# A change to a kernel

A Trainium2 kernel in raw Bass. Each change is traced through the code before it is run; then its result is given, and at the end why.

## The inputs

From the reference program:

~~~python
kernel_name = 'mk_gnn_resnorm_d2_gnn_r8_6a9ec3'
~~~

The reference program's inputs, by name, type and shape:

~~~text
x: float32 [6250, 128]
src: int32 [100000]
dst: int32 [100000]
edge_attr_2: float32 [100000, 2]
edge_attr_8: float32 [100000, 8]
L0_gnn_Wq: float32 [128, 128]
L0_gnn_bq: float32 [128]
L0_gnn_Wk: float32 [128, 128]
L0_gnn_bk: float32 [128]
L0_gnn_Wv: float32 [128, 128]
L0_gnn_bv: float32 [128]
L0_gnn_Wo: float32 [128, 128]
L0_gnn_bo: float32 [128]
L1_gnn_eW1: float32 [258, 128]
L1_gnn_eb1: float32 [128]
L1_gnn_eW2: float32 [128, 128]
L1_gnn_eb2: float32 [128]
L1_gnn_nW1: float32 [256, 128]
L1_gnn_nb1: float32 [128]
L1_gnn_nW2: float32 [128, 128]
L1_gnn_nb2: float32 [128]
~~~

## The kernel

This version passes the check below. Parts that the changes do not touch are left out, as marked.

~~~python
from contextlib import ExitStack
import concourse.bass as bass
from concourse import mybir
ALU = mybir.AluOpType
ACT = mybir.ActivationFunctionType
AX_X = mybir.AxisListType.X
F32 = mybir.dt.float32
BF16 = mybir.dt.bfloat16
I32 = mybir.dt.int32
P = 128
N = 6250
E = 100000
F = 128
H = 8
D = F // H
NW = -(-N // P)
NP = NW * P
LAST = N - (NW - 1) * P
ET = 784
LASTE = E - (P - 1) * ET
G = 4
NT = -(-(E // P + NW) // (2 * G)) * 2 * G
SLOTS = NT * P
PAIRS = NT // (2 * G)
R = 16
C_ATTR, C_DST, C_SL, C_ID = 8, 10, 11, 12
WC = NW + 1
NOSLOT = float(1 << 27)
CHUNKS = P // H
CT = NT // CHUNKS
LINE = CT * P
ACC = 4
AROWS = NP + P
ZC = 10
BIG = float(2 ** 100)
EPS = 1e-5
MARK = 1.1
# ... lines 38 to 43 stand in the diff
    return [stack.enter_context(nc.semaphore(n)) for n in names.split()]
class Epoch(ExitStack):
    def __init__(self):
        super().__init__()
        self.taken = []
    def enter_context(self, context):
        got = super().enter_context(context)
        self.taken.append(got)
        return got
def wait_count(eng, sem, count):
    if not isinstance(count, int) or count > 0:
        eng.wait_ge(sem, count)
def constants(c):
    nc, k = c.nc, c.stack
    sb = lambda n, s, d: k.enter_context(nc.sbuf_tensor(n, s, d))
    c.iota = sb("iota", [P, P], F32)
    c.iotab = sb("iota_by_tile", [P, P, PG], BF16)
    c.ident = sb("ident", [P, P], F32)
    c.identb = sb("identb", [P, P], BF16)
    c.tri = sb("tri", [P, P], BF16)
    c.ones = sb("ones", [P, P], BF16)
    c.win = {"src": sb("win_src", [1, NT], I32)}
    c.trash = sb("trash_row", [P, 1], F32)
    c.mark = sb("lane_mark", [P, 1], F32)
    c.unmark = sb("lane_unmark", [P, 1], F32)
    c.two = sb("two_marks", [P, G], F32)
    (s_set, s_lane) = semaphores(nc, c.sems, "const_set lane_number")
    with ExitStack() as t:
        ii = t.enter_context(nc.sbuf_tensor("iota_int", [P, P], I32))
        li = t.enter_context(nc.sbuf_tensor("lane_int", [P, 1], I32))
        lf = t.enter_context(nc.sbuf_tensor("lane_float", [P, 1], F32))
        with nc.Block() as block:
            @block.gpsimd
            def _(pool):
# ... lines 78 to 101 left out
def split_table(c, name):
    nc = c.nc
    s_part, s_rest = semaphores(nc, c.sems, f"{name}_part {name}_rest")
# ... lines 105 to 118 left out
def load_edges(c, a, e):
    nc = c.nc
    s_def, s_ids, s_win, s_lane = semaphores(nc, c.sems, "defaults_set ids_in window_of lane_of")
    c.s_rfill, c.s_azero = semaphores(nc, c.stack, "records_filled sums_zeroed")
    s_zero, s_rcopy = semaphores(nc, c.sems, "fill_zeroed record_parts")
    e.s_in, e.s_tail = semaphores(nc, c.stack, "edges_in tails_set")
# ... lines 125 to 172 left out
def each_pair(eng, step, lead=0, lag=0):
# ... lines 174 to 176 left out
    with eng.Fori(2, IT // 2 - 2) as i:
        for b in range(2):
            step(i, b)
    for i in range(IT // 2 - 2, IT // 2 + lag):
        for b in range(2):
            step(i, b)
def pair_at(i, b, by):
    n = b + by
    at = i + n // 2
    return at, n % 2, not isinstance(at, int) or 0 <= at < IT // 2
def count_nodes(c, e):
    nc = c.nc
    s_win, s_lane, s_mm, s_step, s_turn, s_past, s_row, s_cnt, s_pre = semaphores(
        nc, c.sems, "count_windows count_lanes counted base_step ends_turned tile_past tile_windows "
        "node_counts nodes_before")
    s_z, s_f, s_io, s_rec = semaphores(nc, c.sems, "zero_set float_masks tile_iota record_attrs")
    with ExitStack() as t:
# ... lines 194 to 214 left out
        with nc.Block() as block:
# ... lines 216 to 237 left out
            def _(dve):
# ... lines 239 to 249 left out
                dve.wait_ge(s_mm, IT + 1)
# ... lines 251 to 259 left out
                dve.wait_ge(s_turn, 1)
                dve.wait_ge(s_z, 3)
                step(dve.tensor_copy(endc[0:NW, :], ps_e[0:NW, 0:1]))
                dve.wait_ge(s_io, 2)
                dve.tensor_scalar(past[:, :], tio[:, :], endc[:, 0:1], None, ALU.is_ge).then_inc(s_past, 1)
                for j in range(2):
                    dve.wait_ge(s_row, j + 1)
                    dve.tensor_scalar(c.win["src"][0:1, j * HT:(j + 1) * HT], ps_w[j][0:1, 0:HT], float(NW - 1), None,
                                      ALU.min)
            @block.tensor
            def _(pe):
                pe.wait_ge(s_z, 1)
                pe.wait_ge(s_f, 2)
                pe.matmul(ps_c[:, 0:WC], c.ones[:, :], zero[:, 0:WC], start=True, stop=False)
                def count(i, b):
                    g = 2 * i + b
                    pe.wait_ge(s_win, g + 1)
                    pe.wait_ge(s_lane, g + 1)
                    for k in range(PG):
                        ins = pe.matmul(ps_c[:, 0:WC], ohl[:, b, :, k], ohw[:, b, :, k],
                                        start=False, stop=False, skip_group_check=True)
                    ins.then_inc(s_mm, 1)
                each_pair(pe, count)
                pe.matmul(ps_c[:, 0:WC], c.ones[:, :], zero[:, 0:WC], start=False, stop=True).then_inc(s_mm, 1)
                pe.wait_ge(s_cnt, 1)
                pe.matmul(ps_n[:, 0:NW], onef[:, :], hist[:, :], start=True, stop=True)
                pe.matmul(ps_n[:, 256:256 + NW], trif[:, :], hist[:, :], start=True, stop=True).then_inc(s_pre, 1)
                pe.wait_ge(s_step, 4)
                pe.transpose(ps_e[0:NW, 0:P], ends[:, :], c.ident[:, :]).then_inc(s_turn, 1)
                for j in range(2):
                    pe.wait_ge(s_past, 1)
                    pe.matmul(ps_w[j][:, 0:HT], c.ones[:, :], past[:, j * HT:(j + 1) * HT],
                              start=True, stop=True).then_inc(s_row, 1)
def place_and_project(c, e, a):
    nc = c.nc
    names = ("place_onehot_n place_onehot_w place_turned place_onehot_t place_gram place_earlier place_table_kept "
# ... lines 296 to 302 stand in the diff
    with ExitStack() as t:
        sb = lambda n, s, d: t.enter_context(nc.sbuf_tensor(n, s, d))
        ohl = sb("place_oh", [P, 2, P, PG], BF16)
        ohw = sb("place_ohw", [P, 2, WC, PG], BF16)
        lt = sb("place_oh_t", [P, PG, P], BF16)
        ltf = sb("place_oh_tf", [P, 2, PG, P], F32)
        gm = sb("place_earlier", [P, 2, PG, P], BF16)
        kept = sb("place_table", [P, 2, PG + 1, WC], F32)
        own = sb("place_masked", [P, PG, WC], F32)
        slot = sb("slot", [P, PG], F32)
        sloti = sb("sloti", [P, PG], I32)
        tile = sb("slot_tile_16", [P, PG], I32)
        mul = sb("slot_mul", [P, PG], I32)
        chunk = sb("slot_chunk_i", [P, PG], I32)
        lane = sb("slot_lane_f", [P, PG], F32)
        line = sb("slot_line_f", [P, PG], F32)
        idx = sb("row_idx", [P, 2, PG], I32)
        out = sb("rec_out", [P, 2, PG, R], F32)
        w = sb("w_qkv", [P, 3 * F], F32)
        bias = sb("b_qkv", [1, 3 * F], F32)
        one = sb("one_row", [1, P], F32)
        xt = sb("xt", [P, P], F32)
        kt = sb("k_rows", [P, F], F32)
        qv = sb("qv_rows", [P, 2 * F], F32)
        qp = sb("qv_parts", [P, 3, 2 * F], BF16)
        qr = sb("qv_rests", [P, 2, 2 * F], F32)
        pst = t.enter_context(nc.psum_tensor("ps_place_t", [P, PG * P], BF16))
        psg = t.enter_context(nc.psum_tensor("ps_gram", [P, PG * P], F32))
        pss = [t.enter_context(nc.psum_tensor(f"ps_slots{b}", [P, 512], F32)) for b in range(2)]
        pstab = t.enter_context(nc.psum_tensor("ps_table", [P, 512], F32))
        psx = t.enter_context(nc.psum_tensor("ps_qkv", [P, 512], F32))
        slots = [pss[b][:, 0:PG * WC].rearrange("p (k w) -> p k w", w=WC) for b in range(2)]
        with nc.Block() as block:
            @block.sync
            def _(sp):
# ... lines 338 to 343 left out
                def store(win):
                    sp.wait_ge(s_k, win + 1)
# ... lines 346 to 356 left out
            def _(dve):
# ... lines 358 to 387 left out
                def tables(win):
                    dve.wait_ge(s_qp, 3 * win + 3)
                    dve.sem_inc(s_ptab, 1)
                    dve.tensor_copy(c.tab[:, :, bass.ds(win * F, F)], qp[:, :, 0:F])
                    dve.tensor_copy(c.vtab[:, :, bass.ds(win * F, F)], qp[:, :, F:2 * F])
                def finish(i, b):
                    g = 2 * i + b
                    win = i if b == 1 else None
                    dve.wait_ge(s_slots, g + 1)
                    dve.tensor_tensor(own[:, :, :], slots[b], ohw[:, b].rearrange("p w k -> p k w"), ALU.mult).then_inc(s_msk, 1)
                    if win is not None:
                        part(win, 0)
                    dve.wait_ge(s_msk, g + 1)
                    dve.tensor_reduce(slot[:, :], own[:, :, :], AX_X, ALU.add).then_inc(s_red, 1)
                    if win is not None:
                        rest(win, 0)
                    dve.wait_ge(s_red, g + 1)
                    dve.tensor_copy(sloti[:, :], slot[:, :]).then_inc(s_int, 1)
                    dve.wait_ge(s_int, g + 1)
                    dve.tensor_scalar(tile[:, :], sloti[:, :], 7, 4, ALU.arith_shift_right,
                                      ALU.logical_shift_left).then_inc(s_tile, 1)
                    if win is not None:
                        part(win, 1)
                    dve.wait_ge(s_tile, g + 1)
                    dve.tensor_scalar(mul[:, :], tile[:, :], 1261.0, None, ALU.mult).then_inc(s_mul, 1)
                    dve.scalar_tensor_tensor(out=lane[:, :], in0=tile[:, :], scalar=-float(P // CHUNKS), in1=slot[:, :],
                                             op0=ALU.mult, op1=ALU.add).then_inc(s_lane, 1)
                    if win is not None:
                        rest(win, 1)
                    dve.wait_ge(s_mul, g + 1)
                    dve.tensor_scalar(chunk[:, :], mul[:, :], 20, None, ALU.arith_shift_right).then_inc(s_chunk, 1)
                    dve.wait_ge(s_lane, g + 1)
                    dve.scalar_tensor_tensor(out=line[:, :], in0=lane[:, :], scalar=float(NT), in1=tile[:, :],
                                             op0=ALU.mult, op1=ALU.add).then_inc(s_line, 1)
                    if win is not None:
# ... lines 423 to 429 stand in the diff
                    if win is not None:
                        tables(win)
                def step(i, b):
                    for by, work in ((1, earlier), (2, nodes), (0, finish), (2, windows)):
                        at, half, there = pair_at(i, b, by)
                        if there:
                            work(at, half)
                each_pair(dve, step, lead=1)
            @block.scalar
            def _(act):
                for acc in c.acc_dram:
                    rows = acc.rearrange("(p r) f -> p (r f)", p=P)
                    for j in range(AROWS // P // ZC):
                        act.dma_start(rows[:, j * ZC * F:(j + 1) * ZC * F], c.fill[:, :]).then_inc(c.s_azero, 16)
                def keep(i, b):
                    g = 2 * i + b
                    wait_count(act, s_slots, g - 1)
                    act.wait_ge(s_hist, g + 1)
                    act.activation(kept[:, b].rearrange("p k w -> p (k w)"), pstab[:, 0:(PG + 1) * WC],
                                   ACT.Copy).then_inc(s_tab, 1)
                def turned(i, b):
                    g = 2 * i + b
                    act.wait_ge(s_tr, g + 1)
                    wait_count(act, s_gram, g)
                    wait_count(act, s_slots, g - 1)
                    act.activation(lt[:, :, :].rearrange("p k n -> p (k n)"), pst[:, :], ACT.Copy).then_inc(s_lt, 1)
                    act.activation(ltf[:, b].rearrange("p k n -> p (k n)"), pst[:, :], ACT.Copy).then_inc(s_lt, 1)
                def window(win):
                    act.wait_ge(s_mm, win + 1)
                    wait_count(act, s_qp, 3 * win)
                    act.activation(qv[:, 0:F], psx[:, 0:F], ACT.Copy, scale=0.25)
                    act.activation(qv[:, F:2 * F], psx[:, 2 * F:3 * F], ACT.Copy).then_inc(s_qv, 1)
                    wait_count(act, s_kout, 16 * win)
                    act.activation(kt[:, :], psx[:, F:2 * F], ACT.Copy).then_inc(s_k, 1)
                def step(i, b):
# ... lines 465 to 467 left out
                    if b == 0 and (not isinstance(i, int) or 0 <= i < NW):
# ... lines 469 to 474 left out
            def _(pe):
                pe.wait_ge(s_w, 96)
                pe.wait_ge(s_one, 1)
                def project(win):
                    pe.wait_ge(s_x, 16 * win + 16)
                    wait_count(pe, s_qv, win)
                    wait_count(pe, s_k, win)
# ... lines 482 to 497 left out
                def count(i, b):
                    g = 2 * i + b
                    table = pstab[:, 0:(PG + 1) * WC].rearrange("p (k w) -> p k w", w=WC)
                    before = e.start[:, :] if isinstance(g, int) and g == 0 else kept[:, 1 - b, PG, :]
# ... lines 502 to 507 left out
                                        ohw[:, b, :, k].unsqueeze(1).to_broadcast([P, PG - k, WC]),
                                        start=False, stop=True, skip_group_check=True)
                    ins.then_inc(s_hist, 1)
                def slots_of(i, b):
                    g = 2 * i + b
                    pe.wait_ge(s_gm, g + 1)
                    pe.wait_ge(s_tab, g + 1)
                    pe.wait_ge(s_lt, 2 * g + 2)
                    wait_count(pe, s_msk, g - 1)
                    for k in range(PG):
                        pe.matmul(slots[b][:, k, :], ltf[:, b, k, :], kept[:, b, k, :], start=True, stop=False)
                        ins = pe.matmul(slots[b][:, k, :], gm[:, b, k, :], ohw[:, b, :, k], start=False, stop=True)
                    ins.then_inc(s_slots, 1)
                def step(i, b):
                    here = pair_at(i, b, 0)[2]
                    ahead, half, any_ahead = pair_at(i, b, 1)
                    later, later_half, any_later = pair_at(i, b, 2)
                    if here:
                        slots_of(i, b)
                    if any_ahead:
                        count(ahead, half)
                        gram(ahead, half)
                    if b == 0 and here:
                        project(i)
                    if any_later:
                        turn(later, later_half)
                each_pair(pe, step, lead=1)
            @block.gpsimd
            def _(pool):
                pool.memset(one[:, :], 1.0).then_inc(s_one, 1)
                pool.wait_ge(c.s_rfill, 16 * (NT // RF))
                def send(i, b):
                    g = 2 * i + b
                    pool.wait_ge(s_rec, g + 1)
# ... lines 542 to 553 stand in the diff
    for g in range(-lead, rings * RING):
        step(g, g % RING)
    with eng.Fori(rings, groups // RING - 1) as i:
        for r in range(RING):
            step(RING * i + r, r)
    for g in range(groups - RING, groups + lag):
        step(g, g % RING)
def group_at(g, r, by, groups=NG):
    there = not isinstance(g, int) or 0 <= g + by < groups
# ... lines 563 to 568 stand in the diff
def lane_onehot(dve, c, t0, n, out):
    return dve.tensor_tensor(out, c.iotab[:, :, 0:n], c.lane[:, bass.ds(t0, n)].unsqueeze(1).to_broadcast([P, P, n]),
                             ALU.is_equal)
def load_records(c):
    nc = c.nc
    (s_r,) = semaphores(nc, c.sems, "records_in")
    with nc.Block() as block:
        @block.vector
        def _(dve):
            dve.wait_ge(s_r, 16)
            dve.tensor_copy(c.lane[:, :], c.rec[:, :, C_SL])
        @block.sync
        def _(sp):
            sp.dma_start(c.rec[:, :, :].rearrange("p t r -> p (t r)"), c.rec_dram[:, :]).then_inc(s_r, 16)
            sp.wait_ge(s_r, 16)
def score(c):
    nc = c.nc
    names = ("sc_onehot sc_turned sc_onehot_t sc_q sc_index sc_prod sc_dot sc_score sc_line sc_kept sc_ids sc_ids_t "
             "sc_ids_kept sc_ids_shift sc_steps")
# ... lines 588 to 594 stand in the diff
    with ExitStack() as t:
        sb = lambda n, s, d: t.enter_context(nc.sbuf_tensor(n, s, d))
        oh = sb("sc_oh", [P, 2, P, SG], BF16)
        oht = sb("sc_oht", [P, 2, SG, P], BF16)
        idx = sb("sc_idx", [P, RING, SG], I32)
        kg = sb("sc_k", [P, RING, SG * F], F32)
        prod = sb("sc_prods", [P, SG * F], F32)
        dot = sb("sc_dots", [P, SG, H], F32)
        block_sc = sb("sc_block", [P, 2, P], F32)
        block_id = sb("sc_block_ids", [P, 2, P], F32)
        psq = [t.enter_context(nc.psum_tensor(f"ps_q{b}", [P, 1024], F32)) for b in range(2)]
        pst = t.enter_context(nc.psum_tensor("ps_oht", [P, 1024], BF16))
        psl = t.enter_context(nc.psum_tensor("ps_line", [P, 512], F32))
        psi = t.enter_context(nc.psum_tensor("ps_ids", [P, 512], F32))
        with nc.Block() as block:
            @block.gpsimd
            def _(pool):
                pool.memset(c.idt[:, 0:1], -5.0).then_inc(s_init, 1)
                def gather(g, r):
                    pool.wait_ge(s_idx, g + 1)
# ... lines 615 to 620 stand in the diff
                each_group(pool, gather, groups=NS)
            @block.vector
            def _(dve):
                dve.wait_ge(s_init, 1)
                def index(g, r):
                    dve.tensor_copy(idx[:, r, :], c.rec[:, bass.ds(g * SG, SG), C_DST]).then_inc(s_idx, 1)
                def one_hots(g, r):
                    wait_count(dve, s_tr, g - 1)
                    lane_onehot(dve, c, g * SG, SG, oh[:, r % 2]).then_inc(s_oh, 1)
                def ids(g, r):
                    if r % 2 == 0:
                        wait_count(dve, s_idt, g - 2)
                        dve.tensor_copy(block_id[:, r // 2].rearrange("p (c h) -> p c h", h=H),
                                        c.rec[:, bass.ds(g * SG, CHUNKS), C_ID].unsqueeze(2).to_broadcast([P, CHUNKS, H])
                                        ).then_inc(s_ids, 2)
                flat = dot[:, :, :].rearrange("p k h -> p (k h)")
                def product(g, r):
                    dve.wait_ge(s_q, g + 1)
                    dve.wait_ge(s_k[r], ring_count(g, r, 16 * SG))
                    dve.tensor_tensor(prod[:, :], psq[r % 2][:, :], kg[:, r, :], ALU.mult).then_inc(s_prod, 1)
                def dots(g, r):
                    dve.wait_ge(s_prod, g + 1)
                    dve.tensor_reduce(flat, prod[:, :].rearrange("p (j d) -> p j d", d=D), AX_X,
                                      ALU.add).then_inc(s_dot, 1)
                def add_mask(g, r):
                    dve.wait_ge(s_dot, g + 1)
                    if r % 2 == 0:
                        wait_count(dve, s_line, g - 2)
                    dve.tensor_tensor(block_sc[:, r // 2, r % 2 * GH:(r % 2 + 1) * GH].rearrange("p (k h) -> p k h", h=H),
                                      dot[:, :, :], c.rec[:, bass.ds(g * SG, SG), 0:H], ALU.add).then_inc(s_sc, 1)
                def breaks(g, r):
                    if r % 2 == 0:
                        return
                    dve.wait_ge(s_idk, g + 1)
                    if isinstance(g, int) and g == 1:
                        dve.tensor_copy(c.first_id[:, :], c.idt[:, 1:2])
                    dve.tensor_tensor(c.pen[:, bass.ds((g - 1) * GH, P)], c.idt[:, 1:P + 1], c.idt[:, 0:P],
                                      ALU.not_equal).then_inc(s_steps, 2)
                def step(g, r):
                    for by, work in ((0, product), (3, index), (3, one_hots), (0, dots), (0, ids), (-2, breaks),
                                     (0, add_mask)):
                        at, slot, there = group_at(g, r, by, NS)
                        if there:
                            work(at, slot)
                each_group(dve, step, lead=3, lag=2, rings=2, groups=NS)
            @block.scalar
            def _(act):
                def one_hots(g, r):
                    act.wait_ge(s_tr, g + 1)
                    wait_count(act, s_q, g - 1)
                    act.activation(oht[:, r % 2].rearrange("p k n -> p (k n)"), pst[:, :], ACT.Copy).then_inc(s_oht, 1)
                def lines(g, r):
                    if r % 2 == 0:
                        return
                    act.wait_ge(s_line, g + 1)
                    act.activation(c.sc[:, bass.ds((g - 1) * GH, P)], psl[:, 0:P], ACT.Copy).then_inc(s_kept, 2)
                    act.wait_ge(s_idt, g + 1)
                    wait_count(act, s_steps, g - 1)
                    if not (isinstance(g, int) and g == 1):
# ... lines 680 to 682 left out
                def step(g, r):
                    for by, work in ((2, one_hots), (-1, lines)):
                        at, slot, there = group_at(g, r, by, NS)
                        if there:
                            work(at, slot)
                each_group(act, step, lead=2, lag=1, rings=2, groups=NS)
            @block.tensor
            def _(pe):
                def turn(g, r):
                    pe.wait_ge(s_oh, g + 1)
                    wait_count(pe, s_oht, g)
                    for k in range(SG):
                        ins = pe.transpose(pst[:, k * P:(k + 1) * P], oh[:, r % 2, :, k], c.identb[:, :])
                    ins.then_inc(s_tr, 1)
                def queries(g, r):
# ... lines 698 to 701 left out
                    for k in range(SG):
# ... lines 703 to 715 left out
                def step(g, r):
                    for by, work in ((2, turn), (1, queries), (-1, lines)):
                        at, slot, there = group_at(g, r, by, NS)
                        if there:
                            work(at, slot)
                each_group(pe, step, lead=2, lag=1, rings=2, groups=NS)
def softmax(c):
    nc = c.nc
    names = ("sm_step sm_masks sm_cols sm_shifted sm_heads sm_spread sm_less sm_exp sm_sum")
    (s_step, s_mask, s_col, s_shift, s_head, s_spread, s_less, s_exp, s_sum) = semaphores(
        nc, c.sems, names)
    QUARTERS = 4
    QL = LINE // QUARTERS
    with ExitStack() as t:
# ... lines 730 to 749 left out
        with nc.Block() as block:
            @block.vector
            def _(dve):
# ... lines 753 to 771 left out
                dve.sem_inc(s_col, 1)
# ... lines 773 to 782 left out
                dve.sem_inc(s_col, 1)
# ... lines 784 to 787 left out
                def carried(n, at, neutral, along, back, op0, op1):
                    step(dve.tensor_scalar(cols[:, 0:CHUNKS], by_chunk[:, :], at, None, ALU.mult))
                    dve.sem_inc(s_col, 1)
# ... lines 791 to 798 left out
                    dve.sem_inc(s_spread, 1)
# ... lines 800 to 846 left out
def weigh(c):
# ... lines 848 to 850 left out
    (s_oh, s_tr, s_oht, s_v, s_dst, s_away, s_row, s_same, s_con, s_mrg, s_first, s_pick, s_idx, s_out) = semaphores(
        nc, c.sems, names)
    s_sent = semaphores(nc, c.stack, "we_sent0 we_sent1 we_sent2 we_sent3")
    s_turn, s_added, s_pad = semaphores(nc, c.sems, "we_scatter_turn we_sum_free we_padded")
    s_inv, s_weight, s_first_turned, s_kept = semaphores(
        nc, c.sems, "we_inverse we_weight we_first_turned we_weight_kept")
# ... lines 857 to 859 left out
    with ExitStack() as t:
# ... lines 861 to 865 left out
        dst = sb("we_dsts", [P, RING, G], F32)
        away = sb("we_aways", [P, RING, G], F32)
        first = sb("we_firsts", [P, 2, G], F32)
        pick = sb("we_picks", [P, 2, G], F32)
        idx = sb("we_idx", [P, RING, G], I32)
        con = sb("we_rows", [P, 2, G, F + 1], F32)
        rows = sb("we_merged_rows", [P, RING, G, F + 1], F32)
# ... lines 873 to 878 left out
        with nc.Block() as block:
            @block.gpsimd
            def _(pool):
                def scatter(g, r):
                    pool.wait_ge(s_out, g + 1)
                    pool.wait_ge(s_idx, g + 1)
                    pool.sem_inc(s_turn, 1)
                    for k in range(G):
                        wait_count(pool, s_sent[k], 16 * g)
                        pool.sem_inc(s_added, 1)
                        pool.indirect_dma_start(c.acc_dram[k][:, :], bass.IndirectOffsetOnAxis(ap=idx[:, r, k:k + 1], axis=0),
                                                rows[:, r, k, 0:F], None, compute_op=ALU.add).then_inc(s_sent[k], 16)
                each_group(pool, scatter)
                for k in range(G):
                    pool.wait_ge(s_sent[k], 16 * NG)
            @block.vector
            def _(dve):
                dve.tensor_copy(con[:, :, :, F], c.mark[:, 0:1].unsqueeze(2).to_broadcast([P, 2, G])).then_inc(s_pad, 1)
                def inverse(g, r):
                    if r == 0:
                        cols = bass.ds(g * GH, P)
                        dve.reciprocal(total[:, cols], total[:, cols]).then_inc(s_inv, RING)
                def divide(g, r):
                    if r == 0:
                        cols = bass.ds(g * GH, P)
                        dve.wait_ge(s_inv, g + RING)
                        wait_count(dve, s_kept, g)
                        dve.tensor_tensor(share[:, :], c.sc[:, cols], total[:, cols], ALU.mult).then_inc(s_weight, RING)
                def front(g, r):
# ... lines 908 to 910 left out
                    wait_count(dve, s_same, g - RING + 1)
                    dve.tensor_copy(dst[:, r, :], rec[:, :, C_DST]).then_inc(s_dst, 1)
                    wait_count(dve, s_pick, g - RING + 1)
# ... lines 914 to 921 left out
                def weighed(g, r):
                    b = r % 2
                    dve.wait_ge(s_v, g + 1)
                    dve.wait_ge(s_kept, g - r + RING)
# ... lines 926 to 939 left out
                def index(g, r):
                    b = r % 2
                    dve.wait_ge(s_pick, g + 1)
                    for k in range(G):
                        wait_count(dve, s_sent[k], 16 * (g - RING + 1))
                    dve.tensor_scalar(idx[:, r, :], pick[:, b, :], c.trash[:, 0:1], None, ALU.add).then_inc(s_idx, 1)
                def step(g, r):
                    for by, work in ((-2, test), (-1, alike), (-2, choose), (2, front), (-2, index), (-1, weighed),
                                     (3, divide), (4, inverse)):
                        at, slot, there = group_at(g, r, by)
                        if there:
                            work(at, slot)
# ... lines 952 to 955 left out
            def _(act):
                def weights(g):
                    act.activation(c.sc[:, bass.ds(g * GH, P)], psw, ACT.Copy).then_inc(s_kept, RING)
                def turned(g, r):
                    act.wait_ge(s_tr, g + 1)
                    if r == RING - 1 and group_at(g, r, 1)[2]:
# ... lines 962 to 965 left out
                def leave(g, r):
                    act.wait_ge(s_mrg, g + 1)
                    for k in range(G):
                        wait_count(act, s_sent[k], 16 * (g - RING + 1))
                    wait_count(act, s_first, g - RING + 1)
                    act.activation(rows[:, r], merged[r % 2][:, :, 0:F + 1], ACT.Copy).then_inc(s_out, 1)
                def step(g, r):
                    for by, work in ((0, turned), (-2, leave)):
                        at, slot, there = group_at(g, r, by)
                        if there:
                            work(at, slot)
# ... lines 977 to 980 left out
            def _(pe):
                pe.wait_ge(s_pad, 1)
                def turn_weights(g):
                    pe.wait_ge(s_weight, g + RING)
                    return pe.transpose(psw, share[:, :], c.ident[:, :])
                turn_weights(0).then_inc(s_first_turned, 1)
                pe.wait_ge(s_kept, RING)
                def turn(g, r):
# ... lines 989 to 991 left out
                    if r == RING - 1 and group_at(g, r, 1)[2]:
# ... lines 993 to 1022 left out
                def step(g, r):
                    for by, work in ((1, turn), (0, values), (-1, merge), (0, rows_of)):
                        at, slot, there = group_at(g, r, by)
                        if there:
                            work(at, slot)
                each_group(pe, step, lead=1, lag=1)
def collect(c):
    nc = c.nc
    s_add, s_tr, s_out = semaphores(nc, c.sems, "co_added co_turned co_sums")
    s_in = semaphores(nc, c.sems, "co_in0 co_in1")
# ... lines 1033 to 1086 left out
def batch_size(g):
    return NW % BW if isinstance(g, int) and g == BATCHES - 1 else BW
# ... lines 1089 to 1091 left out
def at_batches(g, b, works):
    for by, work in works:
        if not isinstance(g, int) or 0 <= g + by < BATCHES:
# ... lines 1095 to 1099 left out
def add_projected(c, a):
    nc = c.nc
    s_w, s_set, s_turn, s_acc, s_o, s_res = semaphores(nc, c.sems, "ap_in ap_set ap_turn ap_acc ap_o ap_res")
    s_x = semaphores(nc, c.sems, "ap_x_in0 ap_x_in1")
    with ExitStack() as t:
# ... lines 1105 to 1111 left out
        with nc.Block() as block:
# ... lines 1113 to 1129 left out
            def _(act):
                def sums_in(g, b):
                    n = batch_size(g) * P
                    wait_count(act, s_o, g - 1)
                    act.sem_inc(s_turn, 1)
# ... lines 1135 to 1162 left out
def normalise_table(c, name, rows, last):
    nc = c.nc
    (s_eps, s_sum, s_mean, s_cen, s_sq, s_var, s_std, s_rstd, s_norm, s_out) = semaphores(
        nc, c.sems, " ".join(f"{name}_{n}" for n in "eps sum mean centred square var std rstd normed out".split()))
# ... lines 1167 to 1235 left out
def edge_inputs(c, a):
    nc = c.nc
    s_w, s_set, s_turn, s_dturn, s_xs, s_tr, s_x1t, s_x1tab, s_ab, s_a, s_b = semaphores(
        nc, c.sems, "ei_in ei_set ei_turn ei_dve_turn ei_rows ei_turned ei_x1t ei_x1_table ei_ab ei_a ei_b")
    s_bo = semaphores(nc, c.sems, "ei_b_out0 ei_b_out1")
    with ExitStack() as t:
# ... lines 1242 to 1251 left out
        with nc.Block() as block:
# ... lines 1253 to 1256 left out
            def _(sp):
# ... lines 1258 to 1260 left out
                def store(g, b):
                    sp.wait_ge(s_b, g + 1)
# ... lines 1263 to 1267 left out
            def _(act):
                def rows_in(g, b, m):
                    wait_count(act, s_tr, g - 1)
                    act.sem_inc(s_turn, 1)
# ... lines 1272 to 1277 left out
                def destination_half(g, b, m):
                    act.wait_ge(s_ab, g + 1)
                    wait_count(act, s_bo[b], batch_count(g, b) - 16)
                    act.activation(bt[:, b, 0:m, :].rearrange("p w f -> p (w f)"), psb[b][:, 0:m * F],
                                   ACT.Copy).then_inc(s_b, 1)
# ... lines 1283 to 1285 left out
            def _(pe):
# ... lines 1287 to 1294 left out
                def halves(g, b, m):
                    pe.wait_ge(s_x1t, g + 1)
                    wait_count(pe, s_a, g - 1)
                    wait_count(pe, s_b, g - 1)
# ... lines 1299 to 1306 left out
            def _(dve):
                def table(g, b, m):
                    dve.wait_ge(s_x1t, g + 1)
                    dve.sem_inc(s_dturn, 1)
                    dve.tensor_copy(c.x1t[:, bass.ds(g * BW * P, m * P)], x1t[:, b, 0:m * P]).then_inc(s_x1tab, 1)
                def source_half(g, b, m):
                    dve.wait_ge(s_ab, g + 1)
                    dve.sem_inc(s_dturn, 1)
                    dve.tensor_copy(c.work[:, bass.ds(g * BW * F, m * F)], psa[b][:, 0:m * F]).then_inc(s_a, 1)
                each_batch(dve, lambda g, b: at_batches(g, b, ((0, table), (-1, source_half))), lag=1)
def attribute_parts(c, a, parts, weights):
    nc = c.nc
    s_w, s_part, s_rest, s_wp, s_sel, s_z = semaphores(nc, c.sems, "ap_w ap_part ap_rest ap_wp ap_sel ap_zeroed")
# ... lines 1320 to 1340 left out
                attrs = c.rec[:, :, C_ATTR:C_ATTR + 2]
                dve.tensor_copy(rest[:, :, :], attrs).then_inc(s_rest, 1)
                dve.wait_ge(s_rest, 1)
                for i in range(3):
                    dve.tensor_copy(view(i), flat).then_inc(s_part, 1)
                    dve.wait_ge(s_part, i + 1)
                    if i < 2:
                        dve.tensor_tensor(flat, flat, view(i), ALU.subtract).then_inc(s_rest, 1)
                        dve.wait_ge(s_rest, i + 2)
                dve.wait_ge(s_w, 16 * (K // 2))
                for i in range(3):
                    dve.tensor_copy(wp[:, i, :], wr[:, :]).then_inc(s_wp, 1)
                    dve.wait_ge(s_wp, 2 * i + 1)
                    dve.tensor_tensor(wr[:, :], wr[:, :], wp[:, i, :], ALU.subtract).then_inc(s_wp, 1)
                    dve.wait_ge(s_wp, 2 * i + 2)
                dve.tensor_reduce(pair[:, :], c.ident[:, 0:K].rearrange("p (n a) -> p n a", a=2), AX_X,
                                  ALU.add).then_inc(s_sel, 1)
                dve.wait_ge(s_sel, 1)
                dve.tensor_reduce(sel[:, :, :], pair[:, :].rearrange("p (j i k) -> p j k i", j=3, i=3), AX_X,
                                  ALU.add).then_inc(s_sel, 1)
                dve.wait_ge(s_sel, 2)
                n = 2
                for k in range(G):
                    dve.tensor_scalar(weights[:, k, :], wp[:, 0, :], sel[:, 0, k:k + 1], None, ALU.mult).then_inc(s_sel, 1)
                    n += 1
                    for i in (1, 2):
                        dve.wait_ge(s_sel, n)
                        dve.scalar_tensor_tensor(out=weights[:, k, :], in0=wp[:, i, :], scalar=sel[:, i, k:k + 1],
                                                 in1=weights[:, k, :], op0=ALU.mult, op1=ALU.add).then_inc(s_sel, 1)
                        n += 1
def edges(c, a):
    nc = c.nc
    names = ("ed_weights ed_padded ed_onehot ed_onehot_f ed_turned ed_onehot_t ed_index ed_attr ed_z ed_sum_z ed_h "
             "ed_h_turned ed_h_t ed_o ed_f ed_sums ed_added ed_bias")
# ... lines 1375 to 1381 stand in the diff
        sb = lambda n, s, d: t.enter_context(nc.sbuf_tensor(n, s, d))
        parts = c.work[:, 0:NT * 3].bitcast(BF16)
        wc = sb("w_attr", [P, G, F], BF16)
        attribute_parts(c, a, parts, wc)
        w2 = sb("w_2", [P, F], F32)
        b2 = sb("b_2", [P, F], F32)
        b2p = sb("b_2_parts", [P, 3, F], BF16)
        b2k = sb("b_2_rows", [P, F], BF16)
        oh = sb("ed_oh", [P, RING, P, G], BF16)
        ohf = sb("ed_ohf", [P, 2, P, G], F32)
        oht = sb("ed_oht", [P, 2, G + 1, P], BF16)
        idx = sb("ed_idx", [P, RING, G], I32)
        bg = sb("ed_bg", [P, RING, G * F], F32)
        attr = sb("ed_attrs", [P, RING, P], BF16)
        h = sb("ed_hs", [P, 2, G * F], F32)
        ht = sb("ed_hts", [P, 2, GP], F32)
        ef = sb("ed_efs", [P, 2, G, F], F32)
        pst = t.enter_context(nc.psum_tensor("ps_ed_oht", [P, 1024], BF16))
        psz = [t.enter_context(nc.psum_tensor(f"ps_z{b}", [P, 512], F32)) for b in range(2)]
        psh = t.enter_context(nc.psum_tensor("ps_ed_ht", [P, 512], F32))
        pso = [t.enter_context(nc.psum_tensor(f"ps_ed_o{b}", [P, 512], F32)) for b in range(2)]
        pss = [t.enter_context(nc.psum_tensor(f"ps_ed_s{b}", [P, 512], F32)) for b in range(2)]
        with nc.Block() as block:
            @block.sync
            def _(sp):
                sp.dma_start(w2[:, :], a["eW2"]).then_inc(s_w, 16)
                sp.dma_start(b2[:, :], row_vector(a["eb2"], F)).then_inc(s_w, 16)
            @block.gpsimd
            def _(pool):
                pool.memset(attr[:, :, :], 0.0).then_inc(s_pad, 1)
                def gather(g, r):
                    pool.wait_ge(s_idx, g + 1)
# ... lines 1414 to 1419 stand in the diff
                each_group(pool, gather)
            @block.vector
            def _(dve):
                def index(g, r):
                    dve.tensor_copy(idx[:, r, :], c.rec[:, bass.ds(g * G, G), C_DST]).then_inc(s_idx, 1)
                def front(g, r):
                    wait_count(dve, s_tr, g - RING + 1)
                    wait_count(dve, s_ohf, g - RING + 1)
                    lane_onehot(dve, c, g * G, G, oh[:, r]).then_inc(s_oh, 1)
                    dve.tensor_copy(attr[:, r, 0:K].rearrange("p (j x) -> p j x", j=3),
                                    parts[:, bass.ds(g * 6 * G, 6 * G)].unsqueeze(1).to_broadcast([P, 3, 6 * G])
                                    ).then_inc(s_at, 1)
                def summed(g, r):
                    b = r % 2
                    dve.wait_ge(s_z, g + 1)
                    dve.wait_ge(s_b[r], ring_count(g, r, 16 * G))
                    wait_count(dve, s_htr, g - 1)
                    dve.tensor_tensor(h[:, b, :], psz[b][:, :], bg[:, r, :], ALU.add).then_inc(s_zs, 1)
                def widen(g, r):
                    dve.wait_ge(s_oh, g + 1)
                    wait_count(dve, s_sum, g - 1)
                    dve.tensor_copy(ohf[:, r % 2].rearrange("p n k -> p (n k)"),
                                    oh[:, r].rearrange("p n k -> p (n k)")).then_inc(s_ohf, 1)
                def back(g, r):
                    win = load_windows(dve, c, c.dve_regs, "src", g)
                    dve.wait_ge(s_sum, g + 1)
                    for k in range(G):
                        dve.wait_ge(s_add, G * g + k + 1)
                        acc = c.vals[:, bass.ds(win[k] * P, P)]
                        dve.tensor_tensor(acc, acc, pss[r % 2][:, k * P:(k + 1) * P], ALU.add).then_inc(s_add, 1)
                def step(g, r):
                    for by, work in ((-1, summed), (3, index), (-2, widen), (2, front), (-4, back)):
                        at, slot, there = group_at(g, r, by)
                        if there:
                            work(at, slot)
                dve.memset(c.vals[:, :], 0.0).then_inc(s_add, 1)
                dve.wait_ge(s_pad, 1)
                dve.wait_ge(s_w, 32)
                n = 0
                for j in range(3):
                    dve.tensor_copy(b2p[:, j, :], b2[:, :]).then_inc(s_bias, 1)
                    n += 1
                    dve.wait_ge(s_bias, n)
                    if j < 2:
                        dve.tensor_tensor(b2[:, :], b2[:, :], b2p[:, j, :], ALU.subtract).then_inc(s_bias, 1)
                        n += 1
                        dve.wait_ge(s_bias, n)
                dve.tensor_scalar(b2k[:, :], b2p[:, 0, :], c.ident[:, 0:1], None, ALU.mult).then_inc(s_bias, 1)
                for j in (1, 2):
                    n += 1
                    dve.wait_ge(s_bias, n)
                    dve.scalar_tensor_tensor(out=b2k[:, :], in0=b2p[:, j, :], scalar=c.ident[:, j:j + 1],
                                             in1=b2k[:, :], op0=ALU.mult, op1=ALU.add).then_inc(s_bias, 1)
                each_group(dve, step, lead=3, lag=4, rings=2)
            @block.scalar
            def _(act):
# ... lines 1476 to 1492 left out
                def step(g, r):
                    for by, work in ((-1, hidden), (1, turned), (-1, columns), (-2, feature)):
                        at, slot, there = group_at(g, r, by)
                        if there:
                            work(at, slot)
                each_group(act, step, lead=1, lag=2, rings=2)
            @block.tensor
            def _(pe):
# ... lines 1501 to 1546 left out
                def step(g, r):
                    for by, work in ((1, turn), (0, inputs), (-3, sums), (-1, turn_hidden), (-2, second)):
                        at, slot, there = group_at(g, r, by)
                        if there:
                            work(at, slot)
                each_group(pe, step, lead=1, lag=3, rings=2)
def node_mlp(c, a):
    nc = c.nc
    s_w, s_set, s_pre, s_hid, s_o, s_res = semaphores(nc, c.sems, "nm_in nm_set nm_pre nm_hid nm_o nm_res")
    s_x = semaphores(nc, c.sems, "nm_x1_in0 nm_x1_in1")
# ... lines 1557 to 1619 left out
def clear_semaphores(c, sems):
    nc = c.nc
    with nc.Block() as block:
        @block.gpsimd
        def _(pool):
            for s in sems:
                pool.sem_clear(s)
def program(nc, a, out):
    with ExitStack() as stack:
        c = Ctx()
        c.nc, c.stack = nc, stack
# ... lines 1631 to 1640 left out
        with Epoch() as c.sems:
            constants(c)
            c.tab = sb(stack, "tab", [P, 3, NP], BF16)
            c.lane = sb(stack, "lanes", [P, NT], BF16)
            c.rec = sb(stack, "records", [P, NT, R], F32)
# ... lines 1646 to 1673 left out
            clear_semaphores(c, c.sems.taken)
        c.work = sb(stack, "work", [P, NP], F32)
        c.vals = sb(stack, "vals", [P, NP], F32)
        with ExitStack() as c.sems:
            collect(c)
            c.x1t = sb(stack, "x1t", [P, NP], F32)
# ... lines 1680 to 1704 left out
~~~

## The check

Each version is built for the chip and then run in the instruction-level simulator with its race detector on. The run must end, and the outputs must be finite and agree with the reference within bounds. A version can fail by a data race, a semaphore race, a deadlock, NaN or inf, wrong values, a read of memory that it has not written, or a refusal by the build. The simulator fills memory that was never written with NaN and refuses most reads of bytes that still belong to an earlier tile.

## Change 1, to the kernel above

~~~diff
--- before.py
+++ after.py
@@ -38,6 +38,7 @@
 PG = 8
 IT = ET // PG
 RF = NT // 16
+LANES = 4
 class Ctx:
     pass
 def semaphores(nc, stack, names):
@@ -296,7 +297,8 @@
              "place_counted place_slots masked slot slot_int slot_tile slot_scaled slot_lane slot_chunk slot_line row_index rec_slot")
     (s_ohl, s_ohw, s_tr, s_lt, s_gram, s_gm, s_tab, s_hist, s_slots, s_msk, s_red, s_int, s_tile, s_mul, s_lane, s_chunk,
      s_line, s_idx, s_rec) = semaphores(nc, c.sems, names)
-    s_sent = semaphores(nc, c.stack, "records_sent0 records_sent1")
+    s_sent = semaphores(nc, c.stack, "records_sent0 records_sent1 records_sent2 records_sent3")
+    (s_free,) = semaphores(nc, c.sems, "scatter_free")
     (s_turn,) = semaphores(nc, c.sems, "scatter_turn")
     (s_x, s_kout, s_w, s_one, s_mm, s_qv, s_k, s_qp, s_qr, s_ptab) = semaphores(
         nc, c.sems, "x_in k_out w_in one_set qkv_ready qv_read k_read qv_part qv_rest qv_table")
@@ -423,7 +425,8 @@
                         part(win, 2)
                     dve.wait_ge(s_chunk, g + 1)
                     dve.wait_ge(s_line, g + 1)
-                    wait_count(dve, s_sent[b], 16 * PG * i)
+                    for n in range(LANES):
+                        wait_count(dve, s_sent[n], 16 * (PG // LANES) * (g - 1))
                     dve.scalar_tensor_tensor(out=idx[:, b, :], in0=chunk[:, :], scalar=-float(NT - 1), in1=line[:, :],
                                              op0=ALU.mult, op1=ALU.add).then_inc(s_idx, 1)
                     dve.tensor_copy(out[:, b, :, :], e.rec[:, bass.ds(g * PG, PG), :]).then_inc(s_rec, 1)
@@ -542,12 +545,15 @@
                     pool.wait_ge(s_idx, g + 1)
                     pool.sem_inc(s_turn, 1)
                     for j in range(PG):
+                        n = j % LANES
+                        wait_count(pool, s_sent[n], 16 * ((PG // LANES) * g + j // LANES))
+                        pool.sem_inc(s_free, 1)
                         pool.indirect_dma_start(
                             c.rec_rows, bass.IndirectOffsetOnAxis(ap=idx[:, b, j:j + 1], axis=0),
-                            out[:, b, j, :], None, bounds_check=SLOTS - 1, oob_is_err=False).then_inc(s_sent[b], 16)
+                            out[:, b, j, :], None, bounds_check=SLOTS - 1, oob_is_err=False).then_inc(s_sent[n], 16)
                 each_pair(pool, send)
-                for b in range(2):
-                    pool.wait_ge(s_sent[b], 16 * PG * (IT // 2))
+                for n in range(LANES):
+                    pool.wait_ge(s_sent[n], 16 * (PG // LANES) * IT)
 NG = NT // G
 RING = 4
 def each_group(eng, step, lead=0, lag=0, groups=NG, rings=1):
@@ -563,6 +569,14 @@
     return g + by, (r + by) % RING, there
 def ring_count(g, r, each):
     return (g - r + RING) * (each // RING)
+def few_under_way(pool, arrived, began, g, r, k, size):
+    if k >= LANES:
+        at, slot, n = g, r, k - LANES + 1
+    else:
+        at, slot, n = g - 1, (r - 1) % RING, size - LANES + k + 1
+    if not (isinstance(at, int) and at < 0):
+        pool.wait_ge(arrived[slot], (at - slot) * (16 * size // RING) + 16 * n)
+        pool.sem_inc(began, 1)
 def load_windows(eng, c, regs, side, g, n=1):
     eng.reg_load(regs[:n * G], c.win[side][0:1, bass.ds(g * G, n * G)])
     return [eng.snap(r, min_val=0, max_val=NW - 1) for r in regs[:n * G]]
@@ -588,7 +602,7 @@
     (s_oh, s_tr, s_oht, s_q, s_idx, s_prod, s_dot, s_sc, s_line, s_kept, s_ids, s_idt, s_idk, s_shift,
      s_steps) = semaphores(nc, c.sems, names)
     s_k = semaphores(nc, c.stack, "sc_k_in0 sc_k_in1 sc_k_in2 sc_k_in3")
-    s_turn, s_init = semaphores(nc, c.sems, "sc_gather_turn sc_init")
+    s_turn, s_init, s_began = semaphores(nc, c.sems, "sc_gather_turn sc_init sc_gather_begun")
     SG = 2 * G
     GH = SG * H
     NS = NT // SG
@@ -615,6 +629,7 @@
                     wait_count(pool, s_prod, g - RING + 1)
                     pool.sem_inc(s_turn, 1)
                     for k in range(SG):
+                        few_under_way(pool, s_k, s_began, g, r, k, SG)
                         pool.indirect_dma_start(kg[:, r, k * F:(k + 1) * F], None, c.k_dram[:, :],
                                                 bass.IndirectOffsetOnAxis(ap=idx[:, r, k:k + 1], axis=0)
                                                 ).then_inc(s_k[r], 16)
@@ -1375,7 +1390,7 @@
     (s_w, s_pad, s_oh, s_ohf, s_tr, s_oht, s_idx, s_at, s_z, s_zs, s_h, s_htr, s_ht, s_o, s_f, s_sum,
      s_add, s_bias) = semaphores(nc, c.sems, names)
     s_b = semaphores(nc, c.stack, "ed_b_in0 ed_b_in1 ed_b_in2 ed_b_in3")
-    (s_turn,) = semaphores(nc, c.sems, "ed_gather_turn")
+    s_turn, s_began = semaphores(nc, c.sems, "ed_gather_turn ed_gather_begun")
     K = 9 * 2 * G
     GP = G * P
     with ExitStack() as t:
@@ -1414,6 +1429,7 @@
                     wait_count(pool, s_zs, g - RING + 1)
                     pool.sem_inc(s_turn, 1)
                     for k in range(G):
+                        few_under_way(pool, s_b, s_began, g, r, k, G)
                         pool.indirect_dma_start(bg[:, r, k * F:(k + 1) * F], None, c.b_dram[:, :],
                                                 bass.IndirectOffsetOnAxis(ap=idx[:, r, k:k + 1], axis=0)
                                                 ).then_inc(s_b[r], 16)
~~~

### Trace

1. The hunks in order:
 - `LANES = 4` is a new module constant.
 - `s_sent` in `place_and_project` grows from two to four semaphores on `c.stack`, and `s_free` is added on `c.sems`.
 - DVE `finish`: the reuse guard for `idx[:, b]` and `out[:, b]` becomes four waits on `s_sent[n]`.
 - Pool `send`: each record scatter gets a wait on `s_sent[n]`, an increment of `s_free`, and completion on `s_sent[n]`. The final drain changes to match.
 - `few_under_way` is a new helper that waits on `arrived[slot]` and increments `began`.
 - `score`: `s_began` is added, and the helper is called before each gather into `kg`, with `s_k` and size 8.
 - `edges`: `s_began` is added, and the helper is called before each gather into `bg`, with `s_b` and size 4.

2. Constants. NW = 49. NT = ceil(830/8)·8 = 832. IT = 784/8 = 98. NG = 208 and NS = 832/8 = 104. PG = 8, so PG // LANES = 2 scatters per lane per group. SBUF and PSUM do not grow.

3. Are the scatter lanes counted correctly? The wait is `wait_count(pool, s_sent[n], 16 * ((PG // LANES) * g + j // LANES))`.
 - Group 0, j=0..3: the count is 0 and is skipped. At j=4..7 it is 16 on lanes 0..3, which j=0..3 supply.
 - Group 1: j=0..3 wait for 32, and j=4..7 wait for 48.
 - Middle group 50: 1600, then 1616.
 - Last group 97: 3104, then 3120.
 - Drain: 16·2·98 = 3136 per lane, and each lane receives 196 scatters of 16, which is 3136.
 Before each new scatter, its lane has received every earlier increment. One DMA at most is under way per semaphore, so the value names a unique DMA. This closes.

4. Does DVE still protect the buffers? `idx[:, b]` and `out[:, b]` for group g were last read by group g-2. Groups 0..g-2 give 2(g-1) scatters per lane, which is 32(g-1), and the wait is `16 * (PG // LANES) * (g - 1)`.
 - g=0 gives -32 and g=1 gives 0, both skipped as integers.
 - g=2 waits for 32, which is all of group 0.
 - g=97 waits for 3072, which is groups 0..95.
 Both buffer writes follow the four waits. Lanes are serial, so partial increments of a later DMA cannot fill this count. The guard holds.

5. Can the lanes and the guard form a cycle? DVE for group g needs the sends of g-2. Those need only `s_idx` and the record copy of g-2, plus earlier completions on the lanes. Nothing waits on a later group, so there is no cycle. `s_free` is only incremented by Pool, ends at 98·8 = 784, and has no waiter. Clearing it is done on Pool in a later block.

6. Are the new semaphores too many? The first epoch's visible lists come to roughly 100 names, plus under twenty on `c.stack`. Four more (`s_free`, two `s_sent`, one `s_began`) stay well below the 256 that the Trainium skill's overview gives. `edges` adds one in the later scope, after the epoch has released its own.

7. Is the helper's arithmetic right in `score`, size 8? The base is `(at - slot) * (16 * size // RING)` = 32(at-slot). Each visit to a ring slot adds 128 and visits are four groups apart, so the base is the total of earlier visits.
 - g=0, k=0..3: `at` = -1, skipped.
 - g=0, k=4: waits `s_k[0]` >= 16. At k=7 it waits for 64.
 - g=1, k=0: at=0, slot=0, n = 8-4+0+1 = 5, so `s_k[0]` >= 80. At k=3, n=8 and the wait is 128.
 - g=4, k=0: at=3, slot=3, base 0, so `s_k[3]` >= 80.
 - g=50, k=4: slot 2, base 1536, so the wait is 1552.
 - g=103, k=7: slot 3, base 3200, so the wait is 3264.
 Every count is reachable from gathers already issued, so there is no deadlock.

8. Does each of these waits have only one set of increments that can meet it? At g=0, k=4, Pool has issued k=0, 1, 2 and 3, each with `.then_inc(s_k[r], 16)` on `s_k[0]`. No wait stands between those four. Pool then waits for `s_k[0]` >= 16.
 That value can come from k=0 alone, from k=1, 2 or 3 alone, or from partial increments of several. The formula's intent is that the first one landed, but nothing in the code makes the first gather finish first.

9. Could the common Pool queue order them? The DMA page of the Trainium skill says the opposite: two DMAs through the same engine are not ordered in their writes, nothing orders DMAs across the 16 engines, and with two in flight on one semaphore an intermediate wait can pass before the intended DMA has landed. It asks for one semaphore per in-flight slot. The queue therefore does not close the question. The wait at 16 is ambiguous on its first execution.

10. Does `pool.sem_inc(began, 1)` help? It follows the wait on Pool and touches only `s_began`. It neither separates the four gathers nor identifies which one arrived. It does not close the ambiguity.

11. Is any data harmed by it? The consumer waits `dve.wait_ge(s_k[r], ring_count(g, r, 16 * SG))`. For g=0 that is 4·32 = 128, the full sum of the eight gathers. Reuse of `kg[:, r]` on Pool waits for `s_prod`, which follows that full wait. Values in `kg` therefore stay ordered. The fault is in the semaphore wait itself, not in the data.

12. Does `edges`, size 4, behave alike? k is always below LANES, so at=g-1 and n=k+1. At g=1, k=0 the wait is `s_b[0]` >= 16, while all four gathers of group 0 may be under way on `s_b[0]`. k=1 and k=2 wait for 32 and 48, again intermediate. Only k=3, at 64, is a full sum. The consumer waits for `ring_count(g, r, 64)` = 64, which is full. The ambiguity is the same, and it is met later than `score`.

13. Weighing. The scatter part is sound: one DMA per lane semaphore, and exact counts. The gather part waits for intermediate totals on a semaphore with four DMAs under way, first at `score` g=0, k=4. That is a wait that different increments can meet, and it exists on every schedule. Data, capacity and progress all hold, so wrong values or a hang are not expected. The remaining doubt is whether the detector credits same-queue gathers with an order or ignores a wait used only as a throttle. The forecast is a semaphore race in `score`.

Verdict before the run: it fails with a semaphore race (chance of passing: 27 in 100).

### Result

The version failed with a semaphore race.

~~~text
SemaphoreRace: Pool (I-2149) waits for semaphore $176 sc_k_in0 >= 16, which can be met by Pool (I-2138) (incremented it to 16) and also by Pool (I-2147) (incremented it to 64): on hardware the wait may pass after either.
~~~

## Trying a fix

Step 8 found it: `sc_k_in0 >= 16` (I-2149) is Pool's wait at g=0, k=4; I-2138 reaching 16 and I-2147 reaching 64 fit the gathers k=0 and k=3. For a throttle that waits before each gather, each semaphore needs one gather under way, so lanes replace ring slots, also in `edges` (step 12).

~~~diff
--- before.py
+++ after.py
@@ -570,12 +570,7 @@
 def ring_count(g, r, each):
     return (g - r + RING) * (each // RING)
-def few_under_way(pool, arrived, began, g, r, k, size):
-    if k >= LANES:
-        at, slot, n = g, r, k - LANES + 1
-    else:
-        at, slot, n = g - 1, (r - 1) % RING, size - LANES + k + 1
-    if not (isinstance(at, int) and at < 0):
-        pool.wait_ge(arrived[slot], (at - slot) * (16 * size // RING) + 16 * n)
-        pool.sem_inc(began, 1)
+def few_under_way(pool, arrived, began, g, k, size):
+    wait_count(pool, arrived[k % LANES], 16 * ((size // LANES) * g + k // LANES))
+    pool.sem_inc(began, 1)
 def load_windows(eng, c, regs, side, g, n=1):
     eng.reg_load(regs[:n * G], c.win[side][0:1, bass.ds(g * G, n * G)])
@@ -630,8 +625,8 @@
                     pool.sem_inc(s_turn, 1)
                     for k in range(SG):
-                        few_under_way(pool, s_k, s_began, g, r, k, SG)
+                        few_under_way(pool, s_k, s_began, g, k, SG)
                         pool.indirect_dma_start(kg[:, r, k * F:(k + 1) * F], None, c.k_dram[:, :],
                                                 bass.IndirectOffsetOnAxis(ap=idx[:, r, k:k + 1], axis=0)
-                                                ).then_inc(s_k[r], 16)
+                                                ).then_inc(s_k[k % LANES], 16)
                 each_group(pool, gather, groups=NS)
             @block.vector
@@ -652,5 +647,6 @@
                 def product(g, r):
                     dve.wait_ge(s_q, g + 1)
-                    dve.wait_ge(s_k[r], ring_count(g, r, 16 * SG))
+                    for n in range(LANES):
+                        dve.wait_ge(s_k[n], 16 * (SG // LANES) * (g + 1))
                     dve.tensor_tensor(prod[:, :], psq[r % 2][:, :], kg[:, r, :], ALU.mult).then_inc(s_prod, 1)
                 def dots(g, r):
@@ -1430,8 +1426,8 @@
                     pool.sem_inc(s_turn, 1)
                     for k in range(G):
-                        few_under_way(pool, s_b, s_began, g, r, k, G)
+                        few_under_way(pool, s_b, s_began, g, k, G)
                         pool.indirect_dma_start(bg[:, r, k * F:(k + 1) * F], None, c.b_dram[:, :],
                                                 bass.IndirectOffsetOnAxis(ap=idx[:, r, k:k + 1], axis=0)
-                                                ).then_inc(s_b[r], 16)
+                                                ).then_inc(s_b[k % LANES], 16)
                 each_group(pool, gather)
             @block.vector
@@ -1449,5 +1445,6 @@
                     b = r % 2
                     dve.wait_ge(s_z, g + 1)
-                    dve.wait_ge(s_b[r], ring_count(g, r, 16 * G))
+                    for n in range(LANES):
+                        dve.wait_ge(s_b[n], 16 * (G // LANES) * (g + 1))
                     wait_count(dve, s_htr, g - 1)
                     dve.tensor_tensor(h[:, b, :], psz[b][:, :], bg[:, r, :], ALU.add).then_inc(s_zs, 1)
~~~

Pool waits for every earlier increment of a lane before its next gather, so later increments are ordered after those that DVE counts. DVE waits for all four lanes: 32(g+1) each in `score`, 16(g+1) in `edges`; both end at 3328, what each lane receives. Buffer reuse still follows `s_prod` or `s_zs`. The new risks are a left-out user of `s_k` or `s_b`, and a hidden fault in `edges`. Both look small. Chance of passing: 88 in 100.

The patched version passed the check.

The run confirms the patch in both phases; it was not run on a chip. It cures the fault: each wait of `few_under_way` now equals the total issued on its lane, and at most four gathers stay under way, as the change wanted. Nothing of the change is given up. The `edges` lines were patched in the same run, so no run shows that they failed before. No left-out user of `s_k` or `s_b` broke the check.

## Why change 1 failed

On a semaphore that DMAs raise by 16 each, as here, an increment that a wait for a count does not include is safe only if it is ordered after the wait, or after the increments that the wait counts. The gathers k = 1 to 3 of group 0 were issued before the wait and without waiting for k = 0, so they are neither. The message applies this rule, and the Trainium skill's page on DMA supports it: DMAs in flight on one semaphore do not finish in a fixed order.

Before the change only `product` waited on `s_k[r]`, for the full total of the visits so far, and Pool refilled a slot only after `s_prod`.

By the code, the data on a chip would stay ordered: `product` waits for the whole 128 at g = 0, and `kg` is reused only after `s_prod`. What would be lost is the exact limit on gathers under way, not the data in `kg` (chip not run).

The trace in hindsight. The forecast was right. Step 8 decided it, and step 9 rightly refused queue order as an answer. The doubt in step 13, whether the detector credits same-queue gathers with an order or ignores a throttle wait, is settled for this wait on `sc_k_in0`: it neither takes the increments of the four gathers as ordered by their queue nor ignores the wait. Step 6 rested on a rough count of names; the message is no refusal for semaphores. The second place, in step 12 (`s_b[0]` >= 16 at g = 1, k = 0), was not reached by this message; the patched version no longer has it, as each gather there uses `s_b[k % LANES]` after a wait for 16g.

To carry over. When a throttle is added to DMAs that share a completion semaphore, compare each wait with the total already issued on it. A wait below that total is ambiguous unless the later DMAs were issued only after the awaited count had arrived, as on the lanes of the repair. This holds even where the data's consumer waits for the full sum.
